# A change to a kernel

A Trainium2 kernel in raw Bass. Each change is traced through the code before it is run; then its result is given, and at the end why.

## The inputs

From the reference program:

~~~python
kernel_name = 'mk_gnn_resnorm_d2_gnn_r8_f3c02a'
~~~

The reference program's inputs, by name, type and shape:

~~~text
x: float32 [1250, 768]
src: int32 [40000]
dst: int32 [40000]
edge_type_3: int32 [40000]
node_type_3: int32 [1250]
L0_gnn_W_fc: float32 [64, 64]
L0_gnn_attn_l: float32 [12, 64]
L0_gnn_attn_r: float32 [12, 64]
L0_gnn_W_res: float32 [64, 64]
L1_gnn_node_emb: float32 [3, 128]
L1_gnn_w_rel1: float32 [3, 896, 896]
L1_gnn_w_root1: float32 [896, 896]
L1_gnn_b1: float32 [896]
L1_gnn_w_rel2: float32 [3, 896, 768]
L1_gnn_w_root2: float32 [896, 768]
L1_gnn_b2: float32 [768]
L1_gnn_w_rel3: float32 [3, 768, 768]
L1_gnn_w_root3: float32 [768, 768]
L1_gnn_b3: float32 [768]
~~~

## The kernel

This version passes the check below. Parts that the changes do not touch are left out, as marked.

~~~python
from contextlib import ExitStack
import concourse.bass as bass
from concourse import mybir
ALU = mybir.AluOpType
ACT = mybir.ActivationFunctionType
AX = mybir.AxisListType
F32 = mybir.dt.float32
F32R = mybir.dt.float32r
BF16 = mybir.dt.bfloat16
FP16 = mybir.dt.float16
I32 = mybir.dt.int32
U16 = mybir.dt.uint16
N = 1250
T = 125
NT = N // T
E = 40000
CH = 125
NCH = E // CH
CG = 4
# ... lines 20 to 22 left out
EJ = NCH // EQ
R = 3
# ... lines 25 to 27 left out
KEY = R * WD
BANK = NT // 2
MAGIC = 12582912.0
EXACT = 4096.0
H = 12
HD = 64
D = H * HD
KX = D // 128
D1 = D + 128
SLOPE = 0.2
EPS = 1e-5
# ... lines 39 to 41 left out
def count_matrices(nc, io, dram, csum, nbr, score_cols, ident):
    with ExitStack() as ctx:
        sb = lambda name, shape, dt: ctx.enter_context(nc.sbuf_tensor(name, shape, dt))
        ps = lambda name, shape, dt: ctx.enter_context(nc.psum_tensor(name, shape, dt))
        sem = lambda name: ctx.enter_context(nc.semaphore(name))
# ... lines 47 to 68 left out
        stage = sb("ct_stage", [T + 1, 2, R, NT, T], F32)
# ... lines 70 to 79 left out
        res = sb("res_tile", [T, 2, D // 2], F32)
        rows = sb("score_rows", [2 * H, T], F32)
# ... lines 82 to 93 left out
        half = sem("csum_half"); summed = sem("summed"); turned_c = sem("turned_c"); tp_free = sem("tp_free")
# ... lines 95 to 105 left out
        block = ctx.enter_context(nc.Block())
# ... lines 107 to 151 left out
        def _(pool):
            nc.gpsimd.memset(u[:], 0.0).then_inc(cleared, 1)
            nc.gpsimd.memset(wresT[:], 0.0).then_inc(cleared, 1)
            nc.gpsimd.iota(iota_rem[:], [[1, T], [0, REM_B]], channel_multiplier=0, allow_small_or_imprecise_dtypes=True).then_inc(consts, 1)
            nc.gpsimd.iota(iota_key[:], [[R * N, NT], [N, R], [1, WD]], channel_multiplier=0, allow_small_or_imprecise_dtypes=True).then_inc(consts, 1)
            nc.gpsimd.iota(minus_w[:], [[-WD, NW]], channel_multiplier=0, allow_small_or_imprecise_dtypes=True).then_inc(consts, 1)
            nc.gpsimd.iota(num[:, 0], [[1, NRUN]], base=1, channel_multiplier=0, allow_small_or_imprecise_dtypes=True).then_inc(consts, 1)
            nc.gpsimd.iota(num[:, 1], [[-1, NRUN]], base=NRUN, channel_multiplier=0, allow_small_or_imprecise_dtypes=True).then_inc(consts, 1)
            nc.gpsimd.iota(wst[:], [[WD - 1, 2]], channel_multiplier=WD, allow_small_or_imprecise_dtypes=True).then_inc(consts, 1)
            nc.gpsimd.memset(oh_rem[:, T], 1.0).then_inc(consts, 1)
            nc.gpsimd.memset(nob[:], NOEDGE).then_inc(consts, 1)
            nc.gpsimd.memset(zero[:], 0.0).then_inc(consts, 1)
            with pool.Fori(0, NT // 2) as tt:
                for b in range(2):
                    tile_staged(pool, tt, b)
                    g = tt * 2 + b
                    pool.wait_ge(csum_kept, g)
                    pool.wait_ge(turned_c, g)
                    nc.gpsimd.tensor_tensor(csf[:], stage[0:T, b, 0], stage[0:T, b, 1], ALU.add).then_inc(half, 1)
                    pool.wait_ge(half, g + 1)
                    nc.gpsimd.tensor_tensor(csf[:], csf[:], stage[0:T, b, 2], ALU.add).then_inc(summed, 1)
        @block.vector
        def _(dve):
# ... lines 175 to 199 left out
            for b in range(2):
                q = slice(b * HD, (b + 1) * HD)
                uq = u[q].rearrange("p k c -> p (k c)")
                for m in range(2):
                    at = m * H + b
# ... lines 205 to 262 left out
        def _(act):
# ... lines 264 to 268 left out
            def keep_products(g):
                act.wait_ge(proj_done, g + 1)
                act.wait_ge(proj_out, g * 32)
                at = score_cols[:, :, bass.ds(g, 1), :]
# ... lines 273 to 312 left out
        def _(pe):
            pe.wait_ge(keyed, 2)
            for m, ed in enumerate((rem[:], key[:])):
                for q in range(EQ):
                    ins = nc.tensor.transpose(tp[0:CH, m, q * EJ:(q + 1) * EJ], ed[:, q], ident[0:EJ, 0:EJ])
# ... lines 318 to 334 left out
            def window(tt, w):
                p = w % 2
                wi = tt * (2 * WT) + w
                lo, hi = run_range(pe, wi)
# ... lines 339 to 341 left out
                with pe.Fori(lo, hi) as q:
                    n = pe.snap(items)
                    for b in range(CG):
                        pe.wait_ge(oh_ready[b], n + 1)
                        for m in range(2):
                            ins = nc.tensor.matmul(win[:, p, m, 0:BANK * KEY], oh_rem[:, :, bass.ds(q * CG + b, 1)].rearrange("e s c -> e (s c)"),
# ... lines 348 to 352 left out
            def turn_x(g):
                pe.wait_ge(x_in, g * 16 + 16)
                if not (isinstance(g, int) and g == 0):
                    pe.wait_ge(tp_free, g * 3 - 3)
                for k in range(KX):
                    ins = nc.tensor.transpose(tp[:, k // 3, (k % 3) * T:(k % 3 + 1) * T],
                                              xs[:, k * 128:(k + 1) * 128], ident[0:T, 0:T])
                ins.then_inc(xt_turned, 1)
            def products(g):
# ... lines 362 to 368 left out
                for k in range(KX):
                    ins = nc.tensor.matmul(sc[0:2 * H, 1, 0:T], u[:, k], xT[:, k // 3, k % 3],
                                           start=k == 0, stop=k == KX - 1)
                ins.then_inc(proj_done, 1)
            def turn_sum(tt, b, last=False):
# ... lines 374 to 377 left out
                for s in range(NT):
                    ins = nc.tensor.transpose(tp[0:T, s // 4, (s % 4) * T:(s % 4 + 1) * T], csf[:, s],
                                              ident[0:T, 0:T])
                ins.then_inc(turned_c, 1)
# ... lines 382 to 390 left out
            with pe.Fori(0, NT // 2 - 1) as tt:
# ... lines 392 to 398 left out
def identity(nc, ident):
    with nc.semaphore("id_zero") as id_zero, nc.semaphore("id_done") as id_done, nc.Block() as block:
        @block.gpsimd
        def _(pool):
            nc.gpsimd.memset(ident[:], 0.0).then_inc(id_zero, 1)
# ... lines 404 to 410 stand in the diff
        a1 = sb("a1_all", [T, 2, N], F32)
# ... lines 412 to 418 stand in the diff
        block = ctx.enter_context(nc.Block())
        @block.sync
        def _(sp):
            sp.dma_start(rows[:, 0], dram["scores"][1]).then_inc(a2_in, 16)
            for h in range(H):
                if h >= 2:
# ... lines 425 to 440 stand in the diff
                    nc.vector.tensor_tensor_reduce(junk[:, t % 2], a1[:, h % 2], nbr[:, t], 1.0, -3e38,
                                                   ALU.subtract, ALU.max, tops[:, t, h:h + 1]).then_inc(maxed, 1)
            dve.wait_ge(turned, 1)
            for m, k in enumerate((4, 4, 2)):
                nc.vector.tensor_copy(rows[:, 1, m * 4 * T:(m * 4 + k) * T], pm[0:H, m, 0:k * T]).then_inc(dv, 1)
            dve.wait_ge(dv, 3)
            dve.wait_ge(a2_in, 16)
            nc.vector.tensor_tensor(rows[:, 2], rows[:, 0], rows[:, 1], ALU.add).then_inc(dv, 1)
            dve.wait_ge(dv, 4)
            nc.vector.scalar_tensor_tensor(out=rows[:, 1], in0=rows[:, 2], scalar=SLOPE, in1=rows[:, 2],
                                           op0=ALU.mult, op1=ALU.max).then_inc(dv, 1)
            dve.wait_ge(dv, 5)
            nc.vector.tensor_tensor(rows[:, 2], rows[:, 0], rows[:, 1], ALU.subtract)
            nc.vector.scalar_tensor_tensor(out=rows[:, 3], in0=rows[:, 0], scalar=SLOPE, in1=rows[:, 1],
# ... lines 455 to 460 stand in the diff
            ins.then_inc(turned, 1)
def attention_sum(nc, io, dram, x, res, score_cols, csum, ident):
    with ExitStack() as ctx:
        sb = lambda name, shape, dt: ctx.enter_context(nc.sbuf_tensor(name, shape, dt))
        ps = lambda name, shape, dt: ctx.enter_context(nc.psum_tensor(name, shape, dt))
        sem = lambda name: ctx.enter_context(nc.semaphore(name))
        uv = sb("uv", [T, 2, 2, N], F32)
        ex = sb("ex", [T, 2, 2, N], F32)
        pw = sb("pw", [T, 2, N], F32)
        xh = sb("xh", [T, 2, NT, HD + 1], F32)
        oT = sb("oT", [HD + 1, N], F32)
# ... lines 472 to 484 left out
        block = ctx.enter_context(nc.Block())
        @block.sync
        def _(sp):
            sp.dma_start(wfc[:], io["L0_gnn_W_fc"]).then_inc(w_in, 16)
            with sp.Fori(0, H // 2) as hh:
                for b in range(2):
                    sp.wait_ge(uv_used[b], hh)
                    for m in range(2):
                        sp.dma_start(uv[:, b, m], dram["uv"][m, bass.ds(hh * 2 + b, 1), :].to_broadcast([T, N])
                                     ).then_inc(uv_in[b], 16)
        @block.gpsimd
        def _(pool):
            nc.gpsimd.memset(wfcT[:], 0.0).then_inc(w_clear, 1)
            nc.gpsimd.memset(xh[:], 1.0).then_inc(w_clear, 1)
            pool.wait_ge(w_clear, 2)
            with pool.Fori(0, H // 2) as hh:
                for b in range(2):
                    pool.wait_ge(o_full[b], hh)
                    nc.gpsimd.tensor_copy(xh[:, b, :, 0:HD], x[:, :, bass.ds((hh * 2 + b) * HD, HD)]
                                          ).then_inc(xh_ready[b], 1)
        @block.scalar
        def _(act):
            def keep_sum(hh, b):
                act.wait_ge(o_full[b], hh + 1)
                act.wait_ge(f_full, hh * 2 + b)
                for c, (o, w) in enumerate(ROWS):
                    nc.scalar.copy(oT[:, o:o + w], po[:, b, c, 0:w]).then_inc(o_kept, 1)
            def head(hh, b, before=None):
                act.wait_ge(uv_in[b], hh * 32 + 32)
                for s in range(NT):
                    if s == 2 and before:
                        keep_sum(*before)
                    act.wait_ge(p_ready, (hh * 2 + b) * NT + s - (s > 0 or b > 0))
                    for m in range(2):
                        ins = nc.scalar.activation(ex[:, s % 2, m], uv[:, b, m], ACT.Exp,
                                                   bias=score_cols[:, m, s, bass.ds(hh * 2 + b, 1)])
                        ins.then_inc(e_ready, 1)
                nc.scalar.drain().then_inc(uv_used[b], 1)
            run_heads(act, head, keep_sum)
        @block.vector
        def _(dve):
# ... lines 526 to 529 left out
            def divide(hh, b):
# ... lines 531 to 535 left out
                nc.vector.reciprocal(rden[:], den[:]).then_inc(dn, 1)
                dve.wait_ge(dn, g * 2 + 2)
                for t in range(NT):
                    at = res[:, t, bass.ds(g * HD, HD)]
                    nc.vector.scalar_tensor_tensor(out=at, in0=sums[:, t // 5, t % 5, 0:HD],
                                                   scalar=rden[:, t // 5, t % 5:t % 5 + 1], in1=at,
                                                   op0=ALU.mult, op1=ALU.add).then_inc(f_used, 1)
            def head(hh, b, before=None):
                for s in range(NT):
# ... lines 545 to 551 left out
                    nc.vector.scalar_tensor_tensor(out=pw[:, s % 2], in0=ex[:, s % 2, 0], scalar=CAP, in1=csum[:, s, :],
                                                   op0=ALU.min, op1=ALU.mult).then_inc(p_ready, 1)
            run_heads(dve, head, divide)
        @block.tensor
        def _(pe):
            pe.wait_ge(w_in, 16)
            nc.tensor.transpose(pf[0:HD, 0, 0:HD], wfc[:], ident[0:HD, 0:HD]).then_inc(w_turned, 1)
            pe.wait_ge(w_kept, 2)
            def turn(hh, b):
                g = hh * 2 + b
                pe.wait_ge(o_kept, g * 3 + 3)
                pe.wait_ge(f_used, g * NT)
                for t in range(NT):
                    ins = nc.tensor.matmul(pf[:, t // 5, (t % 5) * (HD + 1):(t % 5 + 1) * (HD + 1)],
                                           oT[:, t * T:(t + 1) * T], wfcT[:], start=True, stop=True)
                ins.then_inc(f_full, 1)
            def head(hh, b, before=None):
                pe.wait_ge(xh_ready[b], hh + 1)
                for s in range(NT):
                    if s == 4 and before:
                        turn(*before)
                    pe.wait_ge(p_ready, (hh * 2 + b) * NT + s + 1)
                    for c, (o, w) in enumerate(ROWS):
                        ins = nc.tensor.matmul(po[:, b, c, 0:w], xh[:, b, s, :], pw[:, s % 2, o:o + w],
                                               start=s == 0, stop=s == NT - 1)
                    ins.then_inc(p_used, 1)
                pe.drain().then_inc(o_full[b], 1)
            run_heads(pe, head, turn)
def run_heads(eng, head, after):
    head(0, 0)
    with eng.Fori(0, H // 2 - 1) as hh:
        head(hh, 1, (hh, 0))
# ... lines 584 to 700 stand in the diff
        self.typed = n == 0
        self.KT = din // 128
        self.S = NG * self.KT
        self.fills = [(self.KT + 1) // 2, self.KT // 2]
        self.before = before
        self.steps = before.steps + (R + 1) * before.S if before else 0
# ... lines 707 to 723 stand in the diff
        ct_in = [sem(f"ct_in{b}") for b in range(3)]
# ... lines 725 to 730 stand in the diff
            def load(L, q, src, k):
                sp.wait_ge(w_lo_done, L.weights + q * L.KT + k - (k > 0))
                sp.dma_start(w_raw[:, k % 2, 0:L.dout], src).then_inc(w_in[k % 2], 16)
            for L in PLANS:
                w_root, w_rel = io[f"L1_gnn_w_root{L.n + 1}"], io[f"L1_gnn_w_rel{L.n + 1}"]
                if L.before:
                    sp.wait_ge(out_done, L.before.outs + NT)
                sp.dma_start(bc[:, 0:L.dout], io[f"L1_gnn_b{L.n + 1}"].rearrange("(a n) -> a n", a=1)
                             .to_broadcast([T, L.dout])).then_inc(bias_in, 16)
                for k in range(L.KT):
                    load(L, 0, w_root[k * 128:(k + 1) * 128, :], k)
                with sp.Fori(0, R) as r:
                    for k in range(L.KT):
# ... lines 744 to 749 stand in the diff
                        pool.wait_ge(agg_done, L.steps + (r * NG + (3, 4, NG + 1, NG + 2, NG)[g]) * L.KT)
# ... lines 751 to 763 stand in the diff
                    fill = (L.n * R + r) * CT_USES[slot] + (g // 2 if slot < 2 else 0)
                    pe.wait_ge(ct_in[slot], (fill + 1) * 16)
                f = slice(k * 128, (k + 1) * 128)
                typed = L.typed and k == L.KT - 1
                rows = R if typed else 128
                left = (lambda s: [hot[:, s]]) if typed else (lambda s: [h_hi[:, s, f], h_lo[:, s, f]])
                if r is None:
                    pairs = [(h, identr[:, j]) for j in range(2) for h in left(2 * g + j)]
                else:
                    pairs = [(h, ct[:, CT_SLOT[g], s]) for s in range(NT) for h in left(s)]
                for i, (a, b) in enumerate(pairs):
                    if not exact:
                        a, b = f32(a), f32(b)
                    ins = nc.tensor.matmul(pa[0:rows, n % 2, 0:GP], a, b, start=i == 0, stop=i == len(pairs) - 1)
                ins.then_inc(agg_done, 1)
            def product(L, q, n, r, exact):
                g, k = divmod(n, L.KT)
                typed = L.typed and k == L.KT - 1
                if g == 0 and typed:
                    b = k % 2
                    pe.wait_ge(w_in[b], (L.filled[b] + q * L.fills[b] + k // 2 + 1) * 16)
                    if r is not None:
                        pe.wait_ge(w_lo_done, L.weights + q * L.KT)
                    for c in range(2):
                        ins = nc.tensor.matmul(pw[:, c, 0:L.half], embT[:], w_raw[:, b, c * L.half:(c + 1) * L.half],
                                               start=True, stop=True)
                    ins.then_inc(emb_w, 1)
# ... lines 791 to 806 stand in the diff
            def sweep(L, q, r=None, exact=True):
                aggregate(L, q, 0, r, exact)
                for n in range(L.S):
                    if n + 1 < L.S:
                        aggregate(L, q, n + 1, r, exact)
                    product(L, q, n, r, exact)
            big = pe.alloc_register("big_counts")
            pe.reg_load(big, many[0:1, 0:1])
            for L in PLANS:
                sweep(L, 0)
                with pe.Fori(0, R) as r:
                    with pe.If_eq(big, 0):
                        sweep(L, r + 1, r)
                    with pe.Else():
# ... lines 821 to 834 stand in the diff
                        b = k % 2
                        if root and L.before:
                            P = L.before
                            act.wait_ge(prod_done, L.steps - P.KT + min(k, P.KT - 1) + 1)
                        if not root:
                            act.wait_ge(prod_done, L.steps + (q * NG - 1) * L.KT + k + 1)
                        if L.typed and k == L.KT - 1:
                            act.wait_ge(emb_w, q + 1)
                            nc.scalar.copy(w_hi[0:R, k, 0:L.dout].rearrange("p (c n) -> p c n", c=2),
                                           pw[:, :, 0:L.half]).then_inc(w_hi_done, 1)
# ... lines 845 to 871 stand in the diff
                    t = 2 * g + j
                    at = acc[:, t, 0:L.dout].rearrange("p (c n) -> p c n", c=2)
# ... lines 874 to 887 stand in the diff
                        dve.wait_ge(w_hi_done, L.weights + q * L.KT + k + 1)
                        if L.typed and k == L.KT - 1:
                            halves = lambda ap: ap.rearrange("p (c n) -> p c n", c=2)
                            nc.vector.tensor_tensor(halves(w_lo[0:R, k, 0:L.dout]), pw[:, :, 0:L.half],
                                                    halves(w_hi[0:R, k, 0:L.dout].bitcast(F32)),
                                                    ALU.subtract).then_inc(w_lo_done, 1)
# ... lines 894 to 903 stand in the diff
                                            g_hi[0:rows, n % 3].bitcast(F32), ALU.subtract).then_inc(lo_done, 1)
                    if k == 0 and g > 0:
                        output(L, q, g - 1, r)
# ... lines 907 to 954 stand in the diff
def kernel(**inputs):
    import numpy as np
    import concourse.bacc as bacc
    from concourse.bass_utils import run_bass_kernel_spmd
    nc = bacc.Bacc("TRN2", target_bir_lowering=False, num_devices=1)
    arrays = {f"in_{n}_dram": np.ascontiguousarray(inputs[n]) for n in _INS}
    io = {n: nc.dram_tensor(f"in_{n}_dram", arrays[f"in_{n}_dram"].shape,
                            mybir.dt.from_np(arrays[f"in_{n}_dram"].dtype), kind="ExternalInput").ap() for n in _INS}
    out = nc.dram_tensor("out_0_dram", (N, D), F32, kind="ExternalOutput").ap()
    build(nc, io, out)
    return run_bass_kernel_spmd(nc, [arrays], core_ids=[0]).results[0]["out_0_dram"]
~~~

## The check

Each version is built for the chip and then run in the instruction-level simulator with its race detector on. The run must end, and the outputs must be finite and agree with the reference within bounds. A version can fail by a data race, a semaphore race, a deadlock, NaN or inf, wrong values, a read of memory that it has not written, or a refusal by the build. The simulator fills memory that was never written with NaN and refuses most reads of bytes that still belong to an earlier tile.

## Change 1, to the kernel above

~~~diff
--- before.py
+++ after.py
@@ -404,7 +404,8 @@
             pool.wait_ge(id_zero, 1)
             nc.gpsimd.affine_select(out=ident[:], in_=ident[:], compare_op=ALU.not_equal, fill=1.0, base=0,
                                     pattern=[[-1, 128]], channel_multiplier=1).then_inc(id_done, 1)
-def attention_maxima(nc, io, dram, x, res, nbr, ident):
+def attention_maxima(nc, io, dram, x, res, nbr, node, ident):
+    identr, inv, hot, embT, many = node
     with ExitStack() as ctx:
         sb = lambda name, shape, dt: ctx.enter_context(nc.sbuf_tensor(name, shape, dt))
         sem = lambda name: ctx.enter_context(nc.semaphore(name))
@@ -412,7 +413,18 @@
         junk = sb("junk", [T, 2, N], F32)
         tops = sb("tops", [T, NT, H], F32)
         rows = sb("rows_b2", [H, 4, N], F32)
+        nt = sb("nt", [T, NT], I32)
+        ntf = sb("ntf", [T, NT], F32)
+        kind = sb("kind", [T, NT, R], F32)
+        emb = sb("emb", [R, 128], F32)
+        part = sb("deg_part", [NT * R, NT, T], F32)
+        deg = sb("deg", [NT * R, T], F32)
+        top_col = sb("top_col", [T, 1], F32)
+        top = sb("top", [1, 1], F32)
         pm = ctx.enter_context(nc.psum_tensor("pm", [128, 3, 512], F32))
+        pd = ctx.enter_context(nc.psum_tensor("pdeg", [128, 512], F32))
+        small_in = sem("small_in"); kinds = sem("kinds"); dc = sem("dv_c0"); deg_sum = sem("deg_sum")
+        deg_turned = sem("deg_turned"); most_in = sem("most_in")
         a1_in = [sem(f"a1_in{b}") for b in range(2)]
         maxed = sem("maxed"); x_in = sem("x_in_b2")
         a2_in = sem("a2_in"); turned = sem("tops_turned"); dv = sem("dv_b2"); uv_out = sem("uv_out")
@@ -425,16 +437,45 @@
                     sp.wait_ge(maxed, (h - 1) * NT)
                 sp.dma_start(a1[:, h % 2], dram["scores"][0, h:h + 1, :].to_broadcast([T, N])).then_inc(a1_in[h % 2], 16)
                 if h == 1:
+                    with nc.allow_non_contiguous_dma(reason="1250 numbers"):
+                        sp.dma_start(nt[:], io["node_type_3"].rearrange("(t p) -> p t", p=T)).then_inc(small_in, 16)
+                    sp.dma_start(emb[:], io["L1_gnn_node_emb"]).then_inc(small_in, 16)
+                    sp.dma_start(part[:], dram["deg"].rearrange("t (r s d) -> (t r) s d", r=R, s=NT)).then_inc(small_in, 16)
                     sp.dma_start(x, io["x"].rearrange("(t p) f -> p t f", p=T)).then_inc(x_in, 16)
-                    sp.dma_start(res[:], dram["res"].rearrange("(t p) f -> p t f", p=T)).then_inc(x_in, 16)
+                    sp.dma_start(res, dram["res"].rearrange("(t p) f -> p t f", p=T)).then_inc(x_in, 16)
             sp.wait_ge(x_in, 32)
             sp.wait_ge(dv, 6)
             sp.dma_start(dram["uv"].rearrange("m h n -> h m n"), rows[:, 2:4]).then_inc(uv_out, 16)
             sp.wait_ge(uv_out, 16)
+        @block.gpsimd
+        def _(pool):
+            nc.gpsimd.iota(kind[:], [[0, NT], [1, R]], channel_multiplier=0, allow_small_or_imprecise_dtypes=True).then_inc(kinds, 1)
+        def node_tables(dve):
+            dve.wait_ge(small_in, 48)
+            dve.wait_ge(kinds, 1)
+            nc.vector.tensor_copy(ntf[:], nt[:]).then_inc(dc, 1)
+            dve.wait_ge(dc, 1)
+            nc.vector.tensor_tensor(hot[:], kind[:], ntf[:, :, None].to_broadcast([T, NT, R]), ALU.is_equal)
+            nc.vector.tensor_reduce(deg[:], part[:].rearrange("q s d -> q d s"), AX.X, ALU.add).then_inc(deg_sum, 1)
+            for j in range(2):
+                nc.vector.tensor_copy(identr[:, j, j * T:(j + 1) * T], ident[0:T, 0:T])
+                nc.vector.tensor_scalar(identr[:, j, (1 - j) * T:(2 - j) * T], ident[0:T, 0:T], 0.0, None, ALU.mult)
+            dve.wait_ge(deg_turned, 1)
+            nc.vector.tensor_copy(embT[:], pd[:, 64:64 + R])
+            nc.vector.tensor_scalar(inv[:], pd[0:T, 0:NT * R], 1.0, None, ALU.max).then_inc(dc, 1)
+            nc.vector.tensor_reduce(top_col[:], pd[0:T, 0:NT * R], AX.X, ALU.max).then_inc(most_in, 1)
+            dve.wait_ge(dc, 2)
+            nc.vector.reciprocal(inv[:], inv[:])
+            dve.wait_ge(deg_turned, 2)
+            nc.vector.tensor_reduce(top[:], pd[0:1, 128:128 + T], AX.X, ALU.max).then_inc(dc, 1)
+            dve.wait_ge(dc, 3)
+            nc.vector.tensor_scalar(many[:], top[:], EXACT, None, ALU.is_gt)
         @block.vector
         def _(dve):
             for h in range(H):
                 dve.wait_ge(a1_in[h % 2], (h // 2 + 1) * 16)
+                if h == 1:
+                    node_tables(dve)
                 for t in range(NT):
                     if h or t >= 2:
                         dve.wait_ge(maxed, h * NT + t - 1)
@@ -455,6 +496,12 @@
                                            op0=ALU.mult, op1=ALU.subtract).then_inc(dv, 1)
         @block.tensor
         def _(pe):
+            pe.wait_ge(small_in, 48)
+            nc.tensor.transpose(pd[:, 64:64 + R], emb[:], ident[0:R, 0:R])
+            pe.wait_ge(deg_sum, 1)
+            nc.tensor.transpose(pd[0:T, 0:NT * R], deg[:], ident[0:NT * R, 0:NT * R]).then_inc(deg_turned, 1)
+            pe.wait_ge(most_in, 1)
+            nc.tensor.transpose(pd[0:1, 128:128 + T], top_col[:], ident[0:T, 0:T]).then_inc(deg_turned, 1)
             pe.wait_ge(maxed, H * NT)
             for t in range(NT):
                 ins = nc.tensor.transpose(pm[0:H, t // 4, (t % 4) * T:(t % 4 + 1) * T], tops[:, t, :], ident[0:T, 0:T])
@@ -584,117 +631,10 @@
         head(hh + 1, 0, (hh, 1))
     head(H // 2 - 1, 1, (H // 2 - 1, 0))
     after(H // 2 - 1, 1)
-def norm_tiles(nc, x, res, dram, name):
-    with ExitStack() as ctx:
-        sb = lambda n, shape, dt: ctx.enter_context(nc.sbuf_tensor(n + name, shape, dt))
-        sem = lambda n: ctx.enter_context(nc.semaphore(n + name))
-        st = sb("st", [T, NT, 2, 6], F32)
-        mv = sb("mv", [T, NT, 2], F32)
-        ve = sb("ve", [T, 3, NT], F32)
-        added = sem("ln_added"); stats = sem("ln_stats"); aggr = sem("ln_aggr"); ve_s = sem("ln_ve")
-        rooted = sem("ln_rooted"); normed = sem("ln_normed"); out_s = sem("ln_out")
-        block = ctx.enter_context(nc.Block())
-        @block.vector
-        def _(dve):
-            for t in range(NT):
-                nc.vector.scalar_tensor_tensor(out=x[:, t], in0=res[:, t, 0:D], scalar=0.0, in1=x[:, t],
-                                               op0=ALU.max, op1=ALU.add).then_inc(added, 1)
-            for t in range(NT):
-                dve.wait_ge(added, t + 1)
-                for m in range(2):
-                    nc.vector.bn_stats(st[:, t, m], x[:, t, m * 384:(m + 1) * 384]).then_inc(stats, 1)
-            for t in range(NT):
-                dve.wait_ge(stats, 2 * t + 2)
-                nc.vector.bn_aggr(mv[:, t], st[:, t]).then_inc(aggr, 1)
-            dve.wait_ge(aggr, NT)
-            nc.vector.tensor_scalar(ve[:, 0], mv[:, :, 1], EPS, None, ALU.add).then_inc(ve_s, 1)
-            dve.wait_ge(rooted, 1)
-            nc.vector.reciprocal(ve[:, 2], ve[:, 1]).then_inc(ve_s, 1)
-            dve.wait_ge(ve_s, 2)
-            for t in range(NT):
-                nc.vector.tensor_scalar(x[:, t], x[:, t], mv[:, t, 0:1], ve[:, 2, t:t + 1], ALU.subtract,
-                                        ALU.mult).then_inc(normed, 1)
-        @block.scalar
-        def _(act):
-            act.wait_ge(ve_s, 1)
-            nc.scalar.activation(ve[:, 1], ve[:, 0], ACT.Sqrt).then_inc(rooted, 1)
-        @block.sync
-        def _(sp):
-            for t in range(NT):
-                sp.wait_ge(normed, t + 1)
-                sp.dma_start(dram[t * T:(t + 1) * T, :], x[:, t]).then_inc(out_s, 16)
-            sp.wait_ge(out_s, 16 * NT)
 GP = 2 * T
 NG = N // GP
 CT_SLOT = [0, 1, 0, 1, 2]
 CT_USES = [2, 2, 1]
-def node_state(nc, io, dram, h_hi, h_lo, acc, hot, embT, identr, inv, many, ident):
-    with ExitStack() as ctx:
-        sb = lambda name, shape, dt: ctx.enter_context(nc.sbuf_tensor(name, shape, dt))
-        sem = lambda name: ctx.enter_context(nc.semaphore(name))
-        nt = sb("nt", [T, NT], I32)
-        ntf = sb("ntf", [T, NT], F32)
-        kind = sb("kind", [T, NT, R], F32)
-        emb = sb("emb", [R, 128], F32)
-        part = sb("deg_part", [NT * R, NT, T], F32)
-        deg = sb("deg", [NT * R, T], F32)
-        top_col = sb("top_col", [T, 1], F32)
-        top = sb("top", [1, 1], F32)
-        pd = ctx.enter_context(nc.psum_tensor("pdeg", [128, 512], F32))
-        small_in = sem("small_in"); x_in = [sem(f"x1_in{b}") for b in range(2)]; kinds = sem("kinds")
-        dv = sem("dv_c0"); deg_sum = sem("deg_sum"); deg_turned = sem("deg_turned"); most_in = sem("most_in")
-        hi = sem("hi_c0"); lo = sem("lo_c0")
-        block = ctx.enter_context(nc.Block())
-        @block.sync
-        def _(sp):
-            with nc.allow_non_contiguous_dma(reason="1250 numbers"):
-                sp.dma_start(nt[:], io["node_type_3"].rearrange("(t p) -> p t", p=T)).then_inc(small_in, 16)
-            sp.dma_start(emb[:], io["L1_gnn_node_emb"]).then_inc(small_in, 16)
-            sp.dma_start(part[:], dram["deg"].rearrange("t (r s d) -> (t r) s d", r=R, s=NT)).then_inc(small_in, 16)
-            for b in range(2):
-                sp.dma_start(acc[:, b * 5:b * 5 + 5, 0:D],
-                             dram["x1"][b * 5 * T:(b + 1) * 5 * T, :].rearrange("(t p) f -> p t f", p=T)).then_inc(x_in[b], 16)
-        @block.gpsimd
-        def _(pool):
-            nc.gpsimd.iota(kind[:], [[0, NT], [1, R]], channel_multiplier=0, allow_small_or_imprecise_dtypes=True).then_inc(kinds, 1)
-        @block.tensor
-        def _(pe):
-            pe.wait_ge(small_in, 48)
-            nc.tensor.transpose(pd[:, 64:64 + R], emb[:], ident[0:R, 0:R])
-            pe.wait_ge(deg_sum, 1)
-            nc.tensor.transpose(pd[0:T, 0:NT * R], deg[:], ident[0:NT * R, 0:NT * R]).then_inc(deg_turned, 1)
-            pe.wait_ge(most_in, 1)
-            nc.tensor.transpose(pd[0:1, 128:128 + T], top_col[:], ident[0:T, 0:T]).then_inc(deg_turned, 1)
-        @block.vector
-        def _(dve):
-            dve.wait_ge(small_in, 48)
-            dve.wait_ge(kinds, 1)
-            nc.vector.tensor_copy(ntf[:], nt[:]).then_inc(dv, 1)
-            dve.wait_ge(dv, 1)
-            nc.vector.tensor_tensor(hot[:], kind[:], ntf[:, :, None].to_broadcast([T, NT, R]), ALU.is_equal)
-            nc.vector.tensor_reduce(deg[:], part[:].rearrange("q s d -> q d s"), AX.X, ALU.add).then_inc(deg_sum, 1)
-            dve.wait_ge(deg_turned, 1)
-            nc.vector.tensor_copy(embT[:], pd[:, 64:64 + R])
-            nc.vector.tensor_scalar(inv[:], pd[0:T, 0:NT * R], 1.0, None, ALU.max).then_inc(dv, 1)
-            nc.vector.tensor_reduce(top_col[:], pd[0:T, 0:NT * R], AX.X, ALU.max).then_inc(most_in, 1)
-            dve.wait_ge(dv, 2)
-            nc.vector.reciprocal(inv[:], inv[:]).then_inc(dv, 1)
-            for j in range(2):
-                nc.vector.tensor_copy(identr[:, j, j * T:(j + 1) * T], ident[0:T, 0:T])
-                nc.vector.tensor_scalar(identr[:, j, (1 - j) * T:(2 - j) * T], ident[0:T, 0:T], 0.0, None, ALU.mult)
-            dve.wait_ge(deg_turned, 2)
-            nc.vector.tensor_reduce(top[:], pd[0:1, 128:128 + T], AX.X, ALU.max).then_inc(dv, 1)
-            dve.wait_ge(dv, 4)
-            nc.vector.tensor_scalar(many[:], top[:], EXACT, None, ALU.is_gt)
-            for t in range(NT):
-                dve.wait_ge(hi, t + 1)
-                nc.vector.tensor_tensor(h_lo[:, t, 0:D], acc[:, t, 0:D], h_hi[:, t, 0:D].bitcast(F32),
-                                        ALU.subtract).then_inc(lo, 1)
-        @block.scalar
-        def _(act):
-            for t in range(NT):
-                act.wait_ge(x_in[t // 5], 16)
-                nc.scalar.copy(h_hi[:, t, 0:D], acc[:, t, 0:D]).then_inc(hi, 1)
 class Plan:
     def __init__(self, n, din, dout, before=None):
         self.n, self.dout, self.half = n, dout, dout // 2
@@ -707,17 +647,22 @@
         self.weights = before.weights + (R + 1) * before.KT if before else 0
         self.filled = [before.filled[b] + (R + 1) * before.fills[b] if before else 0 for b in range(2)]
         self.outs = n * (R + 1) * NT
-        self.turned = (n - 1) * NT
+        self.turned = n * NT
 PLANS = []
 for _n, (_din, _dout) in enumerate(((D1, D1), (D1, D), (D, D))):
     PLANS.append(Plan(_n, _din, _dout, PLANS[-1] if PLANS else None))
-def rgcn_layers(nc, io, dram, bufs):
-    h_hi, h_lo, hot, embT, acc, w_hi, w_lo, w_raw, g_hi, g_lo, ct, bc, identr, inv, many = bufs
+def rgcn_layers(nc, io, dram, out, bufs):
+    f32 = lambda ap: ap.bitcast(F32)
+    h_hi, h_lo, hot, embT, acc, w_hi, w_lo, w_raw, g_hi, g_lo, ct, bc, identr, inv, many, res, back = bufs
     with ExitStack() as ctx:
         sem = lambda name: ctx.enter_context(nc.semaphore(name))
         pa = ctx.enter_context(nc.psum_tensor("pa", [128, 2, 512], F32))
-        pp = ctx.enter_context(nc.psum_tensor("pp", [T, 2, 2, 512], F32))
-        pw = ctx.enter_context(nc.psum_tensor("emb_w_sum", [R, 2, 512], F32))
+        pp = ctx.enter_context(nc.psum_tensor("pp", [T, 3, 2, 512], F32))
+        pw = pp[0:R, 2]
+        sb = lambda name, shape: ctx.enter_context(nc.sbuf_tensor(name, shape, F32))
+        st = sb("norm_stats", [T, 2, 2, 6])
+        mv = sb("norm_mean_var", [T, 2, 2])
+        ve = sb("norm_var_eps", [T, 3, 2])
         bias_in = sem("bias_in")
         w_in = [sem(f"w_raw_in{b}") for b in range(2)]
         w_hi_done = sem("w_hi_done"); w_lo_done = sem("w_lo_done"); emb_w = sem("emb_w")
@@ -725,6 +670,8 @@
         agg_done = sem("agg_done"); hi_done = sem("g_hi_done"); lo_done = sem("g_lo_done")
         prod_done = sem("prod_done"); out_done = sem("out_done")
         h_hi_done = sem("h_hi_done"); h_lo_done = sem("h_lo_done")
+        norm_dv = sem("norm_dv"); rooted = sem("norm_rooted"); normed = sem("normed"); x1_out = [sem(f"x1_out{b}") for b in range(2)]
+        back_in = sem("x1_back"); out_out = sem("out_out")
         block = ctx.enter_context(nc.Block())
         @block.sync
         def _(sp):
@@ -744,6 +691,12 @@
                         load(L, r + 1, w_rel[bass.ds(r, 1), k * 128:(k + 1) * 128, :].rearrange("a p n -> (a p) n"), k)
         @block.gpsimd
         def _(pool):
+            for g in range(NG):
+                if g >= 2:
+                    pool.wait_ge(x1_out[g % 2], 32 * (g // 2))
+                for t in range(2 * g, 2 * g + 2):
+                    pool.wait_ge(normed, t + 1)
+                    pool.dma_start(dram["x1"][t * T:(t + 1) * T, :], acc[:, t, 0:D]).then_inc(x1_out[g % 2], 16)
             for L in PLANS:
                 with pool.Fori(0, R) as r:
                     for g in range(NG):
@@ -751,13 +704,25 @@
                         pool.dma_start(ct[:, CT_SLOT[g]].bitcast(F32),
                                        dram["ct"][bass.ds(r, 1), g].rearrange("a (s p) d -> (a p) s d", p=T)
                                        ).then_inc(ct_in[CT_SLOT[g]], 16)
+            pool.wait_ge(prod_done, PLANS[2].steps)
+            for b in range(2):
+                pool.wait_ge(x1_out[b], 32 * ((NG + 1 - b) // 2))
+            for g in range(NG):
+                pool.wait_ge(out_out, 32 * g)
+                for j in range(2):
+                    t = 2 * g + j
+                    pool.dma_start(back[j], dram["x1"][t * T:(t + 1) * T, :]).then_inc(back_in, 16)
+                for j in range(2):
+                    t = 2 * g + j
+                    pool.wait_ge(normed, NT + t + 1)
+                    pool.dma_start(out[t * T:(t + 1) * T, :], back[j]).then_inc(out_out, 16)
+            pool.wait_ge(out_out, 16 * NT)
         @block.tensor
         def _(pe):
-            f32 = lambda ap: ap.bitcast(F32)
             def aggregate(L, q, n, r, exact):
                 g, k = divmod(n, L.KT)
                 pe.wait_ge(lo_done, L.steps + q * L.S + n - (n > 0))
-                if r is None and k == 0 and L.before:
+                if r is None and k == 0:
                     pe.wait_ge(h_lo_done, L.turned + 2 * g + 2)
                 if r is not None and k == 0:
                     slot = CT_SLOT[g]
@@ -791,16 +756,17 @@
                 pe.wait_ge(lo_done, L.steps + q * L.S + n + 1)
                 if g == 0:
                     pe.wait_ge(w_lo_done, L.weights + q * L.KT + k + 1)
-                if k == 0:
-                    pe.wait_ge(out_done, L.outs + (q * NG + g) * 2)
                 rows = R if typed else 128
                 parts = [(g_hi, w_hi), (g_hi, w_lo), (g_lo, w_hi)]
                 if typed and exact:
                     parts.pop()
                 for j in range(2):
+                    t = 2 * g + j
+                    if k == 0:
+                        pe.wait_ge(out_done, L.outs + q * NT + (t - 2 if t > 2 else 0))
                     for i, (gm, wm) in enumerate(parts):
                         for c in range(2):
-                            ins = nc.tensor.matmul(pp[:, j, c, 0:L.half], gm[0:rows, n % 3, j * T:(j + 1) * T],
+                            ins = nc.tensor.matmul(pp[:, t % 3, c, 0:L.half], gm[0:rows, n % 3, j * T:(j + 1) * T],
                                                    wm[0:rows, k, c * L.half:(c + 1) * L.half],
                                                    start=k == 0 and i == 0, stop=k == L.KT - 1 and i == len(parts) - 1)
                 ins.then_inc(prod_done, 1)
@@ -821,14 +787,20 @@
                         sweep(L, r + 1, r, False)
         @block.scalar
         def _(act):
+            def root_of_variance(i):
+                act.wait_ge(norm_dv, i * 10 + 9)
+                nc.scalar.activation(ve[:, 1], ve[:, 0], ACT.Sqrt).then_inc(rooted, 1)
             def turn(L, g):
                 for t in range(2 * g, 2 * g + 2):
-                    act.wait_ge(agg_done, L.steps)
-                    act.wait_ge(out_done, L.outs - NT + t + 1)
-                    nc.scalar.activation(h_hi[:, t, 0:L.before.dout], acc[:, t, 0:L.before.dout],
-                                         ACT.Relu).then_inc(h_hi_done, 1)
-            def sweep(L, q):
-                root = isinstance(q, int)
+                    if L.before:
+                        act.wait_ge(agg_done, L.steps)
+                        act.wait_ge(out_done, L.outs - NT + t + 1)
+                        nc.scalar.activation(h_hi[:, t, 0:L.before.dout], acc[:, t, 0:L.before.dout],
+                                             ACT.Relu).then_inc(h_hi_done, 1)
+                    else:
+                        act.wait_ge(normed, t + 1)
+                        nc.scalar.copy(h_hi[:, t, 0:D], acc[:, t, 0:D]).then_inc(h_hi_done, 1)
+            def sweep(L, q, root=False, final=False):
                 for n in range(L.S):
                     g, k = divmod(n, L.KT)
                     if g == 0:
@@ -845,27 +817,71 @@
                         else:
                             act.wait_ge(w_in[b], (L.filled[b] + q * L.fills[b] + k // 2 + 1) * 16)
                             nc.scalar.copy(w_hi[:, k, 0:L.dout], w_raw[:, b, 0:L.dout]).then_inc(w_hi_done, 1)
-                    if root and L.before and k == 0 and g == 0:
+                    if root and n == 0:
+                        if not L.before:
+                            root_of_variance(0)
                         turn(L, 0)
-                    if root and L.before and k == 2 and g + 1 < NG:
-                        turn(L, g + 1)
+                    if root and g + 1 < NG:
+                        if not L.before and k == 4:
+                            root_of_variance(g + 1)
+                        if k == (2 if L.before else 5):
+                            turn(L, g + 1)
+                    if final and g and k == 4:
+                        root_of_variance(NG + g - 1)
                     rows = R if L.typed and k == L.KT - 1 else 128
                     act.wait_ge(agg_done, L.steps + q * L.S + n + 1)
                     act.wait_ge(prod_done, L.steps + q * L.S + (n - 2 if n >= 3 else 0))
                     nc.scalar.copy(g_hi[0:rows, n % 3], pa[0:rows, n % 2, 0:GP]).then_inc(hi_done, 1)
             for L in PLANS:
-                sweep(L, 0)
-                with act.Fori(0, R) as r:
+                sweep(L, 0, root=True)
+                final = L is PLANS[-1]
+                with act.Fori(0, R - final) as r:
                     sweep(L, r + 1)
+                if final:
+                    sweep(L, R, final=True)
+                    root_of_variance(2 * NG - 1)
         @block.vector
         def _(dve):
+            def normalize(i, stage, tiles, more):
+                c = i * 10
+                if stage < 2:
+                    j = stage
+                    nc.vector.scalar_tensor_tensor(out=tiles[j], in0=more[j], scalar=0.0, in1=tiles[j],
+                                                   op0=ALU.max, op1=ALU.add).then_inc(norm_dv, 1)
+                    dve.wait_ge(norm_dv, c + j * 3 + 1)
+                    for m in range(2):
+                        nc.vector.bn_stats(st[:, j, m], tiles[j][:, m * 384:(m + 1) * 384]).then_inc(norm_dv, 1)
+                elif stage == 2:
+                    dve.wait_ge(norm_dv, c + 6)
+                    for j in range(2):
+                        nc.vector.bn_aggr(mv[:, j], st[:, j]).then_inc(norm_dv, 1)
+                    dve.wait_ge(norm_dv, c + 8)
+                    nc.vector.tensor_scalar(ve[:, 0], mv[:, :, 1], EPS, None, ALU.add).then_inc(norm_dv, 1)
+                else:
+                    dve.wait_ge(rooted, i + 1)
+                    nc.vector.reciprocal(ve[:, 2], ve[:, 1]).then_inc(norm_dv, 1)
+                    dve.wait_ge(norm_dv, c + 10)
+                    for j in range(2):
+                        nc.vector.tensor_scalar(tiles[j], tiles[j], mv[:, j, 0:1], ve[:, 2, j:j + 1],
+                                                ALU.subtract, ALU.mult).then_inc(normed, 1)
+            def first_norm(g, stage):
+                at = range(2 * g, 2 * g + 2)
+                normalize(g, stage, [acc[:, t, 0:D] for t in at], [res[:, t] for t in at])
+            def last_norm(g, stage):
+                if stage == 0:
+                    dve.wait_ge(back_in, 32 * (g + 1))
+                normalize(NG + g, stage, back, [acc[:, t, 0:D] for t in range(2 * g, 2 * g + 2)])
             def turn(L, g):
                 for t in range(2 * g, 2 * g + 2):
                     dve.wait_ge(h_hi_done, L.turned + t + 1)
-                    P = L.before
-                    nc.vector.scalar_tensor_tensor(out=h_lo[:, t, 0:P.dout], in0=acc[:, t, 0:P.dout], scalar=0.0,
-                                                   in1=h_hi[:, t, 0:P.dout].bitcast(F32), op0=ALU.max,
-                                                   op1=ALU.subtract).then_inc(h_lo_done, 1)
+                    if L.before:
+                        P = L.before
+                        nc.vector.scalar_tensor_tensor(out=h_lo[:, t, 0:P.dout], in0=acc[:, t, 0:P.dout], scalar=0.0,
+                                                       in1=f32(h_hi[:, t, 0:P.dout]), op0=ALU.max,
+                                                       op1=ALU.subtract).then_inc(h_lo_done, 1)
+                    else:
+                        nc.vector.tensor_tensor(h_lo[:, t, 0:D], acc[:, t, 0:D], f32(h_hi[:, t, 0:D]),
+                                                ALU.subtract).then_inc(h_lo_done, 1)
             def output(L, q, g, r):
                 dve.wait_ge(prod_done, L.steps + (q * NG + g + 1) * L.KT)
                 for j in range(2):
@@ -874,14 +890,16 @@
                     if r is None:
                         if j == 0 and g == 0:
                             dve.wait_ge(bias_in, 16 * (L.n + 1))
-                        nc.vector.tensor_tensor(at, pp[:, j, :, 0:L.half],
+                        if not L.before:
+                            dve.wait_ge(x1_out[g % 2], 32 * (g // 2 + 1))
+                        nc.vector.tensor_tensor(at, pp[:, t % 3, :, 0:L.half],
                                                 bc[:, 0:L.dout].rearrange("p (c n) -> p c n", c=2),
                                                 ALU.add).then_inc(out_done, 1)
                     else:
-                        nc.vector.scalar_tensor_tensor(out=at, in0=pp[:, j, :, 0:L.half],
+                        nc.vector.scalar_tensor_tensor(out=at, in0=pp[:, t % 3, :, 0:L.half],
                                                        scalar=inv[:, bass.ds(r + t * R, 1)],
                                                        in1=at, op0=ALU.mult, op1=ALU.add).then_inc(out_done, 1)
-            def sweep(L, q, r=None):
+            def sweep(L, q, r=None, final=False):
                 for n in range(L.S):
                     g, k = divmod(n, L.KT)
                     if g == 0:
@@ -894,10 +912,18 @@
                         else:
                             nc.vector.tensor_tensor(w_lo[:, k, 0:L.dout], w_raw[:, k % 2, 0:L.dout],
                                                     w_hi[:, k, 0:L.dout].bitcast(F32), ALU.subtract).then_inc(w_lo_done, 1)
-                    if r is None and L.before and k == 0 and g == 0:
+                    if r is None and n == 0:
+                        if not L.before:
+                            for stage in range(4):
+                                first_norm(0, stage)
                         turn(L, 0)
-                    if r is None and L.before and k == 2 and g + 1 < NG:
-                        turn(L, g + 1)
+                    if r is None and g + 1 < NG:
+                        if not L.before and 1 <= k <= 4:
+                            first_norm(g + 1, k - 1)
+                        if k == (2 if L.before else 5):
+                            turn(L, g + 1)
+                    if final and g and 1 <= k <= 4:
+                        last_norm(g - 1, k - 1)
                     rows = R if L.typed and k == L.KT - 1 else 128
                     dve.wait_ge(hi_done, L.steps + q * L.S + n + 1)
                     nc.vector.tensor_tensor(g_lo[0:rows, n % 3], pa[0:rows, n % 2, 0:GP],
@@ -907,48 +933,48 @@
                 output(L, q, NG - 1, r)
             for L in PLANS:
                 sweep(L, 0)
-                with dve.Fori(0, R) as r:
+                final = L is PLANS[-1]
+                with dve.Fori(0, R - final) as r:
                     sweep(L, r + 1, r)
-def load_rows(nc, x, dram):
-    with nc.semaphore("x_back") as x_back, nc.Block() as block:
-        @block.sync
-        def _(sp):
-            sp.dma_start(x[:], dram.rearrange("(t p) f -> p t f", p=T)).then_inc(x_back, 16)
-            sp.wait_ge(x_back, 16)
+                if final:
+                    sweep(L, R, R - 1, final=True)
+                    for stage in range(4):
+                        last_norm(NG - 1, stage)
 def build(nc, io, out):
     dram = {name: nc.dram_tensor("s_" + name, list(shape), F32, kind="Internal").ap() for name, shape in {
         "ends": (2, NCH), "ct": (R, NG, N, GP), "deg": (NT, R * NT * T), "scores": (2, H, N), "uv": (2, H, N),
         "x1": (N, D),
         "res": (N, D)}.items()}
     sb = nc.sbuf_tensor
-    with sb("ident", [128, 128], F32) as ident:
+    with ExitStack() as ctx:
+        t = lambda name, shape, dt=F32: ctx.enter_context(sb(name, shape, dt))
+        ident = t("ident", [128, 128])
         identity(nc, ident)
-        with (sb("csum", [T, NT, N], U16) as csum, sb("nbr", [T, NT, N], BF16) as nbr,
-              sb("score_cols", [T, 2, NT, H], F32) as score_cols):
-            count_matrices(nc, io, dram, csum, nbr, score_cols, ident)
-            with sb("x", [T, NT, D], F32) as x_all, sb("res", [T, NT, D], F32) as res:
-                x = x_all[:]
-                attention_maxima(nc, io, dram, x, res, nbr, ident)
-                attention_sum(nc, io, dram, x, res, score_cols, csum, ident)
-                norm_tiles(nc, x, res, dram["x1"], "_1")
-        with sb("acc", [T, NT, D1], F32) as acc:
-            with ExitStack() as ctx:
-                t = lambda name, shape, dt=F32: ctx.enter_context(nc.sbuf_tensor(name, shape, dt))
-                h_hi = t("h_hi", [T, NT, D1], F32R)
-                h_lo = t("h_lo", [T, NT, D1], F32R)
-                identr = t("identr", [T, 2, GP], F32R)
-                inv = t("inv", [T, NT * R])
-                hot = t("hot", [T, NT, R], F32R)
-                embT = t("embT", [128, R])
-                many = t("many", [1, 1], I32)
-                node_state(nc, io, dram, h_hi, h_lo, acc, hot, embT, identr, inv, many, ident)
-                rgcn_layers(nc, io, dram, (
-                    h_hi, h_lo, hot, embT, acc, t("w_hi", [128, D1 // 128, D1], F32R), t("w_lo", [128, D1 // 128, D1], F32R),
-                    t("w_raw", [128, 2, D1]), t("g_hi", [128, 3, GP], F32R), t("g_lo", [128, 3, GP], F32R),
-                    t("ct_in", [T, 3, NT, GP], F32R), t("bias_rows", [T, D1]), identr, inv, many))
-            with sb("x1", [T, NT, D], F32) as x1:
-                load_rows(nc, x1, dram["x1"])
-                norm_tiles(nc, x1, acc, out, "_2")
+        with sb("csum", [128, 2 * D1 * D1 // 128], U16) as c, sb("nbr", [128, 2 * D1 * D1 // 128], BF16) as m:
+            csum, nbr = (a[0:T, 0:NT * N].rearrange("p (t n) -> p t n", t=NT) for a in (c, m))
+        with (sb("under_hi", [128, D // 128, D1], F32), sb("back0", [128, D1], F32) as back0,
+              sb("under_lo", [128, D // 128, D1], F32), sb("back1", [128, D1], F32) as back1):
+            back = [b[0:T, 0:D] for b in (back0, back1)]
+        w_hi = t("w_hi", [128, D1 // 128, D1], F32R)
+        w_lo = t("w_lo", [128, D1 // 128, D1], F32R)
+        score_cols = t("score_cols", [T, 2, NT, H])
+        count_matrices(nc, io, dram, csum, nbr, score_cols, ident)
+        acc = t("acc", [T, NT, D1])
+        with sb("res", [T, NT, D1], F32) as res_place:
+            res = res_place[:, :, 0:D]
+        h_lo = t("h_lo", [T, NT, D1], F32R)
+        identr = t("identr", [T, 2, GP], F32R)
+        inv = t("inv", [T, NT * R])
+        hot = t("hot", [T, NT, R], F32R)
+        embT = t("embT", [128, R])
+        many = t("many", [1, 1], I32)
+        x = acc[:, :, 0:D]
+        attention_maxima(nc, io, dram, x, res, nbr, (identr, inv, hot, embT, many), ident)
+        attention_sum(nc, io, dram, x, res, score_cols, csum, ident)
+        rgcn_layers(nc, io, dram, out, (
+            t("h_hi", [T, NT, D1], F32R), h_lo, hot, embT, acc, w_hi, w_lo,
+            t("w_raw", [128, 2, D1]), t("g_hi", [128, 3, GP], F32R), t("g_lo", [128, 3, GP], F32R),
+            t("ct_in", [T, 3, NT, GP], F32R), t("bias_rows", [T, D1]), identr, inv, many, res, back))
 _INS = ["x", "src", "dst", "edge_type_3", "node_type_3", "L0_gnn_W_fc", "L0_gnn_attn_l", "L0_gnn_attn_r",
         "L0_gnn_W_res", "L1_gnn_node_emb", "L1_gnn_w_rel1", "L1_gnn_w_root1", "L1_gnn_b1", "L1_gnn_w_rel2",
         "L1_gnn_w_root2", "L1_gnn_b2", "L1_gnn_w_rel3", "L1_gnn_w_root3", "L1_gnn_b3"]
~~~

### Trace

1. Hunks in order.
 - `attention_maxima` takes `node`, gains small SBUF tensors, PSUM `pdeg` and semaphores `small_in`, `kinds`, `dv_c0`, `deg_sum`, `deg_turned`, `most_in`. At h == 1 it adds three loads and `node_tables`; PE gains three transposes.
 - `norm_tiles`, `node_state` and `load_rows` go.
 - `Plan.turned` becomes `n * NT`.
 - `rgcn_layers` gets `pp` with 3 slots, `pw = pp[0:R, 2]`, tensors `st`/`mv`/`ve`, and semaphores `norm_dv`, `rooted`, `normed`, `x1_out`, `back_in`, `out_out`.
 - Pool stores x1 before the `ct` loads, and after them reloads `back` and stores `out`.
 - PE waits on `out_done` per tile. ACT and DVE get first and last norms inside the sweeps.
 - `build` overlays csum/nbr on w_hi/w_lo, back on w_hi[6]/w_lo[6], res on h_lo, and x on acc.

2. Overlay sizes. csum holds 2*896*896/128 = 12544 U16 = 25088 B and needs 12500 elements. w_hi is 7*896*4 = 25088 B. `under_hi` 21504 + `back0` 3584 = 25088, so back0 is exactly w_hi[:, 6] and back1 is w_lo[:, 6]. Layer 3 has KT = 6 and touches k 0..5 only. Layer 2's readers end by `pool.wait_ge(prod_done, PLANS[2].steps)`, so the aliasing is closed there.

3. SBUF total in `rgcn_layers`: 512 + 50176 + 960 + 35840 (acc) + 35840 (h_lo) + 2000 + 120 + 120 + 12 + 4 = 125584. Adding h_hi 35840, w_raw 7168, g_hi and g_lo 6000, ct_in 30000 and bias 3584 gives 208176, and norm tensors of 96 + 16 + 24 give 208312. The Trainium skill's SBUF page gives about 208 KiB usable, which leaves about 4500 B for padding. PSUM: pa 2 + pp 6 = 8 banks.

4. `node_tables`. `small_in` reaches 48 from three DMAs, and every waiter wants all 48. `dc` counts ntf 1, inv 2, top 3, matching the waits 1, 2, 3. PE writes `pd` again only after `most_in`, which the last DVE reader of the first set raises. DVE rereads after `deg_turned` 2. `reciprocal` lost its increment, but nothing in this block reads `inv` afterwards. No cycle: SP issues the three loads before its h = 2 wait on `maxed`.

5. `pw` on slot 2 of `pp`. Could PE overwrite output data there? The embedding product comes at n = 6, after k = 0 waited for `L.outs + q * NT`, so tile 8 of the earlier sweep is read. Tile 2 writes slot 2 at g = 1, after product (0,6) waited for `w_lo_done`, hence after both readers of `pw`. For tile t the wait `t - 2` covers outputs 0..t-3: t = 3 wants 1, t = 9 wants 7. Slot reuse is ordered.

6. First norm, layer 1. `norm_dv` per group: 3, 6, 9, 10; ACT waits i*10+9, and DVE waits c+1, c+4, c+6, c+8, c+10. At g = 0, DVE runs stages at k = 1..4, ACT takes the root at k = 4, and both turn at k = 5. PE's aggregate 7 needs `h_lo_done` 4, raised at DVE n = 5, and `lo_done` 6, also reached without n = 6. res tile t is read in stages 0 and 1, before h_lo tile t is written in `turn`. acc is overwritten after `x1_out[g % 2]` reaches 32, 32, 64, 64, 96. Each parity holds one group in flight, since Pool waits 32*(g//2). These counts agree.

7. Last norm: who feeds `back_in`? Pool is one queue. In program order it runs `for L in PLANS: with pool.Fori(0, R) as r: for g in range(NG)`, each load preceded by `pool.wait_ge(agg_done, L.steps + (r * NG + (3, 4, NG + 1, NG + 2, NG)[g]) * L.KT)`. Only after all of them come `prod_done` and the `back` loads.

8. Numbers for layer 3, r = 2, KT = 6, S = 30, counts relative to `L.steps`. The load waits are:
 - g = 0: 13*6 = 78
 - g = 1: 14*6 = 84
 - g = 2: 16*6 = 96
 - g = 3: 17*6 = 102
 - g = 4: 15*6 = 90

 The final sweep is q = 3 and starts at 90. So the g = 3 load waits until 12 aggregates of the final sweep (n = 0..11, groups 0 and 1) are complete.

9. DVE in that sweep is `sweep(L, R, R - 1, final=True)`. At n = 7 (g = 1, k = 1), `if final and g and 1 <= k <= 4: last_norm(g - 1, k - 1)` calls `last_norm(0, 0)`, which does `dve.wait_ge(back_in, 32 * (g + 1))`, that is 32. This stands before the `hi_done` wait and the `lo_done` increment of n = 7. So `lo_done` stops at 90 + 7.

10. Can PE still finish 12 aggregates? `aggregate` waits `lo_done >= L.steps + q * L.S + n - (n > 0)`. n = 8 wants 90 + 7 and goes; n = 9 wants 90 + 8 and does not. PE moreover stops in product 7, which wants `lo_done` 90 + 8. Hence `agg_done` reaches at most 99, below 102.

11. Does another path raise `back_in` or `lo_done`? `back_in` is raised only by Pool's `back[j]` DMAs, and `lo_done` only by DVE's g_lo subtraction. Pool waits for PE (102), PE for DVE (`lo_done` 98), and DVE for Pool (`back_in` 32). The ring is closed and independent of timing. The two branches of `If_eq` use the same `aggregate` waits.

12. Remaining place: `last_norm` stage 0 reads acc tile 2g, which DVE's own `output` wrote two instructions earlier, with no wait on `out_done`. The Trainium skill's Vector page says DRAIN does not make a same-engine read-after-write safe, though it also says one intervening op removed the stale read. That would be a possible race, but the read stands behind the `back_in` wait that never passes.

13. Weighing: overlays, banks and the first norm hold by their counts. The cycle of steps 8 to 11 is certain on every schedule and precedes the unguarded acc read. The expected result is a hang in layer 3's last sweep, with Pool, PE and DVE each waiting.

Verdict before the run: it deadlocks (chance of passing: 4 in 100).

### Result

The version deadlocked.

~~~text
DeadlockException: Deadlock detected!
simulate(): machine quiescent with 52 timeline(s) still parked — deadlock:
  core 0 I-12829: parked on SemWait { wait: SyncWait { sync_type: semaphore, id: 193, ant_name: Some("g_lo_done"), wait_mode: sem_ge_reg, wait_value: None, wait_reg: Some("PE_tmp_12826") }, receive_overhead_ns: 29 }
~~~

## Trying a fix

Step 11, with the numbers of steps 8 to 10: the message's `g_lo_done` wait on PE is one edge of that ring. The first `back` pair must be loaded before layer 3's `ct` loads; later pairs may stay. The `acc` wait missing in step 12 is added too.

~~~diff
--- before.py
+++ after.py
@@ -699,4 +699,10 @@
                     pool.dma_start(dram["x1"][t * T:(t + 1) * T, :], acc[:, t, 0:D]).then_inc(x1_out[g % 2], 16)
             for L in PLANS:
+                if L is PLANS[-1]:
+                    pool.wait_ge(prod_done, L.steps)
+                    for b in range(2):
+                        pool.wait_ge(x1_out[b], 32 * ((NG + 1 - b) // 2))
+                    for j in range(2):
+                        pool.dma_start(back[j], dram["x1"][j * T:(j + 1) * T, :]).then_inc(back_in, 16)
                 with pool.Fori(0, R) as r:
                     for g in range(NG):
@@ -705,10 +711,7 @@
                                        dram["ct"][bass.ds(r, 1), g].rearrange("a (s p) d -> (a p) s d", p=T)
                                        ).then_inc(ct_in[CT_SLOT[g]], 16)
-            pool.wait_ge(prod_done, PLANS[2].steps)
-            for b in range(2):
-                pool.wait_ge(x1_out[b], 32 * ((NG + 1 - b) // 2))
             for g in range(NG):
                 pool.wait_ge(out_out, 32 * g)
-                for j in range(2):
+                for j in range(2 if g else 0):
                     t = 2 * g + j
                     pool.dma_start(back[j], dram["x1"][t * T:(t + 1) * T, :]).then_inc(back_in, 16)
@@ -871,4 +874,5 @@
                 if stage == 0:
                     dve.wait_ge(back_in, 32 * (g + 1))
+                    dve.wait_ge(out_done, PLANS[-1].outs + R * NT + 2 * g + 2)
                 normalize(NG + g, stage, back, [acc[:, t, 0:D] for t in range(2 * g, 2 * g + 2)])
             def turn(L, g):
~~~

Layer 2's products finish without any layer 3 `ct` load, so `back_in` reaches 32 early. The next pair is wanted at n = 13, when the 12 aggregates for the g = 3 load are complete. `back` lies on k = 6 blocks that layer 3 never touches. The new `out_done` wait counts outputs already issued, 112 to 120. Left-out lines and an overlay fault that the hang hid are the remaining risks. Chance of passing: 83 in 100.

The patched version passed the check.

The run confirms that the ring is gone and that the patched version has no fault which the check reports; it was not run on a chip. It cures the deadlock and keeps the norm inside the last sweep. Pool's added waits put no new condition on the `ct` loads, as layer 3's first one already needs 18 of its aggregates, which PE issues after all of layer 2's products. The first `back` pair need not stand before all of layer 3's `ct` loads, as the text before the run says: on Pool's queue it only has to stand ahead of the g = 3 load of r = 2, the one that waits for 102. The added `out_done` wait is unproven, since no run tested it alone; for tile 2g it counts one output more than needed.

## Why change 1 failed

The deciding rule is that an engine's program does not pass an unmet wait, so work behind a paced load inherits that load's wait. It comes from program order on Pool's queue.

Before the change `load_rows` and the second `norm_tiles` ran in their own blocks after `rgcn_layers`, so no sweep waited for a reload.

A chip would hang too: no semaphore increment outside the ring can meet these waits. The Trainium skill's hang page lists unsatisfiable waits as a cause.

The trace in hindsight. The verdict was right. Steps 8 to 11 decided it, and the recount gives the same 102, 99, 98 and 97. The failing run leaves step 12's doubt open, since the read of `acc` was never reached. The patched version guards that read with `dve.wait_ge(out_done, PLANS[-1].outs + R * NT + 2 * g + 2)`, so whether its absence alone would be reported is still not run. The space sum of step 3 is borne out so far as the patched version built and ran to the end.

To carry over. When work that another engine waits for mid-sweep is appended to a queue after paced prefetch loads, compute the largest wait value among the prefetches ahead of it and compare it with the count reached where the other engine first blocks. The last prefetch need not have the largest: here the g = 4 load waits for 90 and the g = 3 load before it for 102.
